# Cross-attention stage: scheduling of the GpSimd queue's per-group work against the VectorE's shared normalisation-root step

A Trainium2 kernel in raw Bass, reviewed for correctness before it was run.

## The reference

~~~python
import numpy as np
import jax
import jax.numpy as jnp
def _softmax(x, axis=-1):
    return jax.nn.softmax(x, axis=axis)
def _gelu(x):
    return jax.nn.gelu(x, approximate=True)
def _silu(x):
    return jax.nn.silu(x)
def _sigmoid(x):
    return jax.nn.sigmoid(x)
def _layernorm(x, axis=-1, eps=1e-05):
    m = jnp.mean(x, axis=axis, keepdims=True)
    v = jnp.var(x, axis=axis, keepdims=True)
    return (x - m) / jnp.sqrt(v + eps)
def _scatter_add(tgt, idx, src, axis=0):
    return tgt.at[idx].add(src)
def _segment_sum(src, seg, n):
    return jax.ops.segment_sum(src, seg, n)
kernel_name = 'mk_decoder_postln_d1_seqx_r4_3601ca'
def setup_inputs(seed: int=0):
    np.random.seed(seed)
    _w = jnp.asarray
    def _rec_inputs():
        import jax
        import jax.numpy as jnp
        _rk = jax.random.key(seed)
        x = -0.0003929 + 0.9999 * jax.random.normal(jax.random.fold_in(_rk, 1), (16, 256, 256), jnp.float32)
        _lenS = 256 - jax.random.randint(jax.random.fold_in(_rk, 7), (16,), 0, max(1, 256 // 4) + 1, jnp.int32)
        _lenS2 = 120 - jax.random.randint(jax.random.fold_in(_rk, 8), (16,), 0, max(1, 120 // 4) + 1, jnp.int32)
        _ctx_768P = jax.random.normal(jax.random.fold_in(_rk, 11), (16, 16, 192), jnp.float32)
        _ctx_768c = jax.random.dirichlet(jax.random.fold_in(_rk, 511), 0.3 * jnp.ones((16,), jnp.float32), (16, 120))
        _ctx_768t = jnp.einsum('bsk,bkd->bsd', _ctx_768c, _ctx_768P)
        _ctx_768t = _ctx_768t * jax.lax.rsqrt(jnp.mean(jnp.square(_ctx_768t)) + 1e-12) * 0.953939
        ctx_768 = -0.00055796 + 0.999787 * (_ctx_768t + 0.3 * jax.random.normal(jax.random.fold_in(_rk, 611), (16, 120, 192), jnp.float32))
        return (x, ctx_768)
    x, ctx_768 = _rec_inputs()
    def _L0_attn_setup():
        import math
        import jax, jax.numpy as jnp
        import numpy as np
        L, D, H, F = (4, 256, 16, 1024)
        HD = D // H
        EPS = 1e-05
        def get_alibi_slopes(num_heads):
            closest = 2 ** math.floor(math.log2(num_heads))
            base = 2 ** (-2 ** (-(math.log2(closest) - 3)))
            slopes = base ** np.arange(1, closest + 1)
            if closest != num_heads:
                extra_base = 2 ** (-2 ** (-(math.log2(2 * closest) - 3)))
                extra = extra_base ** np.arange(1, 2 * (num_heads - closest) + 1, 2)
                slopes = np.concatenate([slopes, extra])
            return jnp.asarray(slopes, dtype=jnp.float32)
        def build_mask(num_heads, T):
            pos = jnp.arange(T)
            dist = pos[None, :] - pos[:, None]
            alibi = get_alibi_slopes(num_heads)[:, None, None] * dist[None]
            causal = jnp.where(dist > 0, -jnp.inf, 0.0).astype(jnp.float32)
            return causal[None] + alibi
        def layer_norm(x, w, b):
            mu = jnp.mean(x, axis=-1, keepdims=True)
            var = jnp.mean(jnp.square(x - mu), axis=-1, keepdims=True)
            return (x - mu) * jax.lax.rsqrt(var + EPS) * w + b
        def mha(x, mask, Wi, bi, Wo, bo):
            B, T, _ = x.shape
            qkv = x @ Wi.T + bi
            q, k, v = jnp.split(qkv, 3, axis=-1)
            q = q.reshape(B, T, H, HD).transpose(0, 2, 1, 3)
            k = k.reshape(B, T, H, HD).transpose(0, 2, 1, 3)
            v = v.reshape(B, T, H, HD).transpose(0, 2, 1, 3)
            scores = jnp.einsum('bhqd,bhkd->bhqk', q, k) / math.sqrt(HD)
            scores = scores + mask[None]
            attn = jax.nn.softmax(scores, axis=-1)
            out = jnp.einsum('bhqk,bhkd->bhqd', attn, v)
            out = out.transpose(0, 2, 1, 3).reshape(B, T, D)
            return out @ Wo.T + bo
        key = jax.random.key(seed)
        ks = jax.random.split(key, 13)
        s = 0.02
        inp = {'x': jax.random.normal(ks[0], (2, 512, D), dtype=jnp.float32), 'in_proj_w': jax.random.normal(ks[1], (L, 3 * D, D), dtype=jnp.float32) * s, 'in_proj_b': jnp.zeros((L, 3 * D), dtype=jnp.float32), 'out_proj_w': jax.random.normal(ks[2], (L, D, D), dtype=jnp.float32) * s, 'out_proj_b': jnp.zeros((L, D), dtype=jnp.float32), 'ffn1_w': jax.random.normal(ks[3], (L, F, D), dtype=jnp.float32) * s, 'ffn1_b': jnp.zeros((L, F), dtype=jnp.float32), 'ffn2_w': jax.random.normal(ks[4], (L, D, F), dtype=jnp.float32) * s, 'ffn2_b': jnp.zeros((L, D), dtype=jnp.float32), 'ln1_w': jnp.ones((L, D), dtype=jnp.float32), 'ln1_b': jnp.zeros((L, D), dtype=jnp.float32), 'ln2_w': jnp.ones((L, D), dtype=jnp.float32), 'ln2_b': jnp.zeros((L, D), dtype=jnp.float32), 'final_w': jnp.ones((D,), dtype=jnp.float32), 'final_b': jnp.zeros((D,), dtype=jnp.float32)}
        return inp
    _L0_attn_all = _L0_attn_setup()
    _L0_attn_in = {k: v for k, v in _L0_attn_all.items() if k in ('in_proj_w', 'in_proj_b', 'out_proj_w', 'out_proj_b', 'ffn1_w', 'ffn1_b', 'ffn2_w', 'ffn2_b', 'ln1_w', 'ln1_b', 'ln2_w', 'ln2_b', 'final_w', 'final_b')}
    del _L0_attn_all
    def _L0_xattn_setup():
        import jax, jax.numpy as jnp
        import numpy as np
        IMAGE_DIM = 256
        TEXT_DIM = 192
        NUM_HEADS = 16
        HEAD_DIM = IMAGE_DIM // NUM_HEADS
        key = jax.random.key(seed)
        ks = jax.random.split(key, 14)
        B, N, M = (4, 1024, 128)
        s_img = 1.0 / np.sqrt(IMAGE_DIM)
        s_txt = 1.0 / np.sqrt(TEXT_DIM)
        s_ff = 1.0 / np.sqrt(2 * IMAGE_DIM)
        return {'x': jax.random.normal(ks[0], (B, N, IMAGE_DIM), jnp.float32), 'y': jax.random.normal(ks[1], (B, M, TEXT_DIM), jnp.float32), 'Wq': jax.random.normal(ks[2], (IMAGE_DIM, IMAGE_DIM), jnp.float32) * s_img, 'bq': jax.random.normal(ks[3], (IMAGE_DIM,), jnp.float32) * s_img, 'Wk': jax.random.normal(ks[4], (TEXT_DIM, IMAGE_DIM), jnp.float32) * s_txt, 'bk': jax.random.normal(ks[5], (IMAGE_DIM,), jnp.float32) * s_txt, 'Wv': jax.random.normal(ks[6], (TEXT_DIM, IMAGE_DIM), jnp.float32) * s_txt, 'bv': jax.random.normal(ks[7], (IMAGE_DIM,), jnp.float32) * s_txt, 'W1': jax.random.normal(ks[8], (IMAGE_DIM, 2 * IMAGE_DIM), jnp.float32) * s_img, 'b1': jax.random.normal(ks[9], (2 * IMAGE_DIM,), jnp.float32) * s_img, 'W2': jax.random.normal(ks[10], (2 * IMAGE_DIM, IMAGE_DIM), jnp.float32) * s_ff, 'b2': jax.random.normal(ks[11], (IMAGE_DIM,), jnp.float32) * s_ff}
    _L0_xattn_all = _L0_xattn_setup()
    _L0_xattn_in = {k: v for k, v in _L0_xattn_all.items() if k in ('Wq', 'bq', 'Wk', 'bk', 'Wv', 'bv', 'W1', 'b1', 'W2', 'b2')}
    del _L0_xattn_all
    def _L0_ffn_setup():
        import jax, jax.numpy as jnp
        import numpy as np
        from jax import lax
        D = 256
        H = 1024
        E = 8
        TOPK = 2
        key = jax.random.key(seed)
        ks = jax.random.split(key, 7)
        s = 0.02
        return {'x': jax.random.normal(ks[0], (2, 512, D), dtype=jnp.float32), 'W1': jax.random.normal(ks[1], (E, D, H), dtype=jnp.float32) * s, 'b1': jnp.zeros((E, H), dtype=jnp.float32), 'W2': jax.random.normal(ks[2], (E, H, D), dtype=jnp.float32) * s, 'b2': jnp.zeros((E, D), dtype=jnp.float32), 'Wr': jax.random.normal(ks[3], (D, E), dtype=jnp.float32) * s, 'br': jnp.zeros((E,), dtype=jnp.float32)}
    _L0_ffn_all = _L0_ffn_setup()
    _L0_ffn_in = {k: v for k, v in _L0_ffn_all.items() if k in ('W1', 'b1', 'W2', 'b2', 'Wr', 'br')}
    del _L0_ffn_all
    return {'x': x, 'ctx_768': ctx_768, 'L0_attn_in_proj_w': _L0_attn_in['in_proj_w'], 'L0_attn_in_proj_b': _L0_attn_in['in_proj_b'], 'L0_attn_out_proj_w': _L0_attn_in['out_proj_w'], 'L0_attn_out_proj_b': _L0_attn_in['out_proj_b'], 'L0_attn_ffn1_w': _L0_attn_in['ffn1_w'], 'L0_attn_ffn1_b': _L0_attn_in['ffn1_b'], 'L0_attn_ffn2_w': _L0_attn_in['ffn2_w'], 'L0_attn_ffn2_b': _L0_attn_in['ffn2_b'], 'L0_attn_ln1_w': _L0_attn_in['ln1_w'], 'L0_attn_ln1_b': _L0_attn_in['ln1_b'], 'L0_attn_ln2_w': _L0_attn_in['ln2_w'], 'L0_attn_ln2_b': _L0_attn_in['ln2_b'], 'L0_attn_final_w': _L0_attn_in['final_w'], 'L0_attn_final_b': _L0_attn_in['final_b'], 'L0_xattn_Wq': _L0_xattn_in['Wq'], 'L0_xattn_bq': _L0_xattn_in['bq'], 'L0_xattn_Wk': _L0_xattn_in['Wk'], 'L0_xattn_bk': _L0_xattn_in['bk'], 'L0_xattn_Wv': _L0_xattn_in['Wv'], 'L0_xattn_bv': _L0_xattn_in['bv'], 'L0_xattn_W1': _L0_xattn_in['W1'], 'L0_xattn_b1': _L0_xattn_in['b1'], 'L0_xattn_W2': _L0_xattn_in['W2'], 'L0_xattn_b2': _L0_xattn_in['b2'], 'L0_ffn_W1': _L0_ffn_in['W1'], 'L0_ffn_b1': _L0_ffn_in['b1'], 'L0_ffn_W2': _L0_ffn_in['W2'], 'L0_ffn_b2': _L0_ffn_in['b2'], 'L0_ffn_Wr': _L0_ffn_in['Wr'], 'L0_ffn_br': _L0_ffn_in['br']}
def reference(x, ctx_768, L0_attn_in_proj_w, L0_attn_in_proj_b, L0_attn_out_proj_w, L0_attn_out_proj_b, L0_attn_ffn1_w, L0_attn_ffn1_b, L0_attn_ffn2_w, L0_attn_ffn2_b, L0_attn_ln1_w, L0_attn_ln1_b, L0_attn_ln2_w, L0_attn_ln2_b, L0_attn_final_w, L0_attn_final_b, L0_xattn_Wq, L0_xattn_bq, L0_xattn_Wk, L0_xattn_bk, L0_xattn_Wv, L0_xattn_bv, L0_xattn_W1, L0_xattn_b1, L0_xattn_W2, L0_xattn_b2, L0_ffn_W1, L0_ffn_b1, L0_ffn_W2, L0_ffn_b2, L0_ffn_Wr, L0_ffn_br):
    import jax
    import jax.numpy as jnp
    def _L0_attn_ref(x, in_proj_w, in_proj_b, out_proj_w, out_proj_b, ffn1_w, ffn1_b, ffn2_w, ffn2_b, ln1_w, ln1_b, ln2_w, ln2_b, final_w, final_b):
        import math
        import jax, jax.numpy as jnp
        import numpy as np
        L, D, H, F = (4, 256, 16, 1024)
        HD = D // H
        EPS = 1e-05
        def get_alibi_slopes(num_heads):
            closest = 2 ** math.floor(math.log2(num_heads))
            base = 2 ** (-2 ** (-(math.log2(closest) - 3)))
            slopes = base ** np.arange(1, closest + 1)
            if closest != num_heads:
                extra_base = 2 ** (-2 ** (-(math.log2(2 * closest) - 3)))
                extra = extra_base ** np.arange(1, 2 * (num_heads - closest) + 1, 2)
                slopes = np.concatenate([slopes, extra])
            return jnp.asarray(slopes, dtype=jnp.float32)
        def build_mask(num_heads, T):
            pos = jnp.arange(T)
            dist = pos[None, :] - pos[:, None]
            alibi = get_alibi_slopes(num_heads)[:, None, None] * dist[None]
            causal = jnp.where(dist > 0, -jnp.inf, 0.0).astype(jnp.float32)
            return causal[None] + alibi
        def layer_norm(x, w, b):
            mu = jnp.mean(x, axis=-1, keepdims=True)
            var = jnp.mean(jnp.square(x - mu), axis=-1, keepdims=True)
            return (x - mu) * jax.lax.rsqrt(var + EPS) * w + b
        def mha(x, mask, Wi, bi, Wo, bo):
            B, T, _ = x.shape
            qkv = x @ Wi.T + bi
            q, k, v = jnp.split(qkv, 3, axis=-1)
            q = q.reshape(B, T, H, HD).transpose(0, 2, 1, 3)
            k = k.reshape(B, T, H, HD).transpose(0, 2, 1, 3)
            v = v.reshape(B, T, H, HD).transpose(0, 2, 1, 3)
            scores = jnp.einsum('bhqd,bhkd->bhqk', q, k) / math.sqrt(HD)
            scores = scores + mask[None]
            attn = jax.nn.softmax(scores, axis=-1)
            out = jnp.einsum('bhqk,bhkd->bhqd', attn, v)
            out = out.transpose(0, 2, 1, 3).reshape(B, T, D)
            return out @ Wo.T + bo
        T = x.shape[1]
        mask = build_mask(H, T)
        for i in range(L):
            xn = layer_norm(x, ln1_w[i], ln1_b[i])
            x = x + mha(xn, mask, in_proj_w[i], in_proj_b[i], out_proj_w[i], out_proj_b[i])
            xn = layer_norm(x, ln2_w[i], ln2_b[i])
            h = jax.nn.gelu(xn @ ffn1_w[i].T + ffn1_b[i], approximate=False)
            x = x + (h @ ffn2_w[i].T + ffn2_b[i])
        return layer_norm(x, final_w, final_b)
    def _L0_xattn_ref(x, y, Wq, bq, Wk, bk, Wv, bv, W1, b1, W2, b2):
        import jax, jax.numpy as jnp
        import numpy as np
        IMAGE_DIM = 256
        TEXT_DIM = 192
        NUM_HEADS = 16
        HEAD_DIM = IMAGE_DIM // NUM_HEADS
        B, N, _ = x.shape
        M = y.shape[1]
        q = (x @ Wq + bq).reshape(B, N, NUM_HEADS, HEAD_DIM)
        k = (y @ Wk + bk).reshape(B, M, NUM_HEADS, HEAD_DIM)
        v = (y @ Wv + bv).reshape(B, M, NUM_HEADS, HEAD_DIM)
        scale = 1.0 / np.sqrt(HEAD_DIM)
        scores = jnp.einsum('bnhd,bmhd->bhnm', q, k) * scale
        attn = jax.nn.softmax(scores, axis=-1)
        out = jnp.einsum('bhnm,bmhd->bnhd', attn, v).reshape(B, N, IMAGE_DIM)
        h = jax.nn.relu(out @ W1 + b1)
        return h @ W2 + b2
    def _L0_ffn_ref(x, W1, b1, W2, b2, Wr, br):
        import jax, jax.numpy as jnp
        import numpy as np
        from jax import lax
        D = 256
        H = 1024
        E = 8
        TOPK = 2
        B, S, _ = x.shape
        xf = x.reshape(-1, D)
        logits = xf @ Wr + br
        topv, _ = lax.top_k(logits, TOPK)
        thresh = topv[:, TOPK - 1:TOPK]
        masked = jnp.where(logits >= thresh, logits, -jnp.inf)
        weights = jax.nn.softmax(masked, axis=-1)
        h = jax.nn.gelu(jnp.einsum('td,edh->eth', xf, W1) + b1[:, None, :], approximate=False)
        expert_out = jnp.einsum('eth,ehd->etd', h, W2) + b2[:, None, :]
        out = jnp.einsum('etd,te->td', expert_out, weights)
        return out.reshape(B, S, D)
    x = _layernorm(x + _L0_attn_ref(x, L0_attn_in_proj_w, L0_attn_in_proj_b, L0_attn_out_proj_w, L0_attn_out_proj_b, L0_attn_ffn1_w, L0_attn_ffn1_b, L0_attn_ffn2_w, L0_attn_ffn2_b, L0_attn_ln1_w, L0_attn_ln1_b, L0_attn_ln2_w, L0_attn_ln2_b, L0_attn_final_w, L0_attn_final_b), axis=-1)
    x = _layernorm(x + _L0_xattn_ref(x, ctx_768, L0_xattn_Wq, L0_xattn_bq, L0_xattn_Wk, L0_xattn_bk, L0_xattn_Wv, L0_xattn_bv, L0_xattn_W1, L0_xattn_b1, L0_xattn_W2, L0_xattn_b2), axis=-1)
    x = _layernorm(x + _L0_ffn_ref(x, L0_ffn_W1, L0_ffn_b1, L0_ffn_W2, L0_ffn_b2, L0_ffn_Wr, L0_ffn_br), axis=-1)
    return x
_drawn_inputs = setup_inputs
def setup_inputs(seed=0):
    import zlib
    import numpy as np
    out = dict(_drawn_inputs(seed))
    spreads = {'L0_attn_in_proj_b': (0.0, 0.1),
     'L0_attn_out_proj_b': (0.0, 0.1),
     'L0_attn_ffn1_b': (0.0, 0.1),
     'L0_attn_ffn2_b': (0.0, 0.1),
     'L0_attn_ln1_w': (1.0, 0.6),
     'L0_attn_ln1_b': (0.0, 0.603),
     'L0_attn_ln2_w': (1.0, 0.6),
     'L0_attn_ln2_b': (0.0, 0.519),
     'L0_attn_final_w': (1.0, 0.2),
     'L0_attn_final_b': (0.0, 0.1),
     'L0_ffn_b1': (0.0, 0.318),
     'L0_ffn_b2': (0.0, 0.1),
     'L0_ffn_br': (0.0, 0.1)}
    factors = {'L0_xattn_bq': 4.662, 'L0_xattn_bk': 8.0}
    for name, (base, spread) in spreads.items():
        noise = np.random.default_rng([zlib.crc32(name.encode()), seed]).standard_normal(out[name].shape)
        drawn = base * np.exp(spread * noise) if base else spread * noise
        out[name] = jnp.asarray(drawn.astype(out[name].dtype))
    for name, factor in factors.items():
        out[name] = (out[name] * factor).astype(out[name].dtype)
    return out
~~~

## The kernel before

This version passed the check below.

Parts that the change does not touch are left out, as marked.

~~~python
from contextlib import ExitStack
import concourse.bass as bass
from concourse import mybir
ALU = mybir.AluOpType
ACT = mybir.ActivationFunctionType
AX = mybir.AxisListType
F32 = mybir.dt.float32
F16 = mybir.dt.float16
BF16 = mybir.dt.bfloat16
P = 128
D = 256
KD = D // P
B, T = 16, 256
N_TOK = B * T
GT = 512
NG = N_TOK // GT
TT = GT // P
GB = GT // T
L = 4
H, HD = 16, 16
F = 1024
KF = F // P
C = 4
S, E_CTX = 120, 192
F2 = 512
KF2 = F2 // P
E = 8
EPS = 1e-5
WS = 64.0
R_MAX = 63
# ... lines 31 to 56 left out
NEWTON = 3
NORM_STEPS = 2 * TT + 3 + 3 * NEWTON
# ... lines 59 to 117 left out
class CrossStart:
    LAG = 5
    NORMS = 3
    SPLITS = ((0, 3 * KD * D), (3 * KD * D, 3 * KD * D + KD * F2), (3 * KD * D + KD * F2, 3 * KD * D + 2 * KD * F2 + KD * E))
    def __init__(self, sb, sem, shared, dram):
# ... lines 123 to 147 left out
        self.stats_in = [sig(f"stats{i}", TT) for i in range(self.NORMS)]
        self.rooted = sig("rooted", n + 3 + 3 * NEWTON)
        self.zf, self.mix, self.z1 = sig("zf", TT), sig("mix", 3), sig("z1", TT)
    def load_constants(self, sp):
# ... lines 152 to 181 left out
    def joint_root(self, dve, n):
        stats, mean_var, var, square, slope, half, root, rooted = (
            self.stats, self.mean_var, self.var, self.square, self.slope, self.half, self.root, self.rooted)
        for i, g in enumerate((n, n - 1, n - self.LAG)):
            if 0 <= g < NG:
                dve.wait_ge(self.stats_in[i].sem, self.stats_in[i].after(g))
                part_from_wait(dve, self.shared["dve_gate"])
        for t in range(self.NORMS * TT):
            dve.bn_aggr(mean_var[:, t, :], stats[:, t, :]).then_inc(rooted.sem, 1)
        k = self.NORMS * TT
        dve.wait_ge(rooted.sem, rooted.after(n, k))
        dve.tensor_scalar(var[:, :], mean_var[:, :, 1], EPS, None, ALU.add).then_inc(rooted.sem, 1)
        dve.wait_ge(rooted.sem, rooted.after(n, k + 1))
        dve.tensor_scalar(half[:, :], var[:, :].bitcast(mybir.dt.int32), 1, None, ALU.logical_shift_right)\
           .then_inc(rooted.sem, 1)
        dve.wait_ge(rooted.sem, rooted.after(n, k + 2))
        dve.tensor_scalar(root[0][:, :].bitcast(mybir.dt.int32), half[:, :], -1.0, float(0x5F3759DF),
                          ALU.mult, ALU.add).then_inc(rooted.sem, 1)
        for i in range(NEWTON):
            k += 3
            y, new = root[i % 2], root[(i + 1) % 2]
            dve.wait_ge(rooted.sem, rooted.after(n, k))
            dve.tensor_tensor(square[:, :], y[:, :], y[:, :], ALU.mult).then_inc(rooted.sem, 1)
            dve.wait_ge(rooted.sem, rooted.after(n, k + 1))
            dve.scalar_tensor_tensor(slope[:, :], square[:, :], -0.5, var[:, :], ALU.mult, ALU.mult)\
               .then_inc(rooted.sem, 1)
            dve.wait_ge(rooted.sem, rooted.after(n, k + 2))
            dve.scalar_tensor_tensor(new[:, :], slope[:, :], 1.5, y[:, :], ALU.add, ALU.mult)\
               .then_inc(rooted.sem, 1)
    def scale_tiles(self, dve, i, n, src, out, done):
        rstd = self.root[NEWTON % 2]
        dve.wait_ge(self.rooted.sem, self.rooted.after(n))
        for t in range(TT):
            at = i * TT + t
# ... lines 216 to 240 left out
def decoder(nc, sb, sem, psum, shared, dram):
    x, ident, ident16, QS, KS, VS = (shared[k] for k in ("x", "ident", "ident16", "QS", "KS", "VS"))
    W, M, SC, O = psum["W"], psum["M"], psum["S"], psum["O"]
    start = shared["start"]
    END_OF = L * NG - 1
    CH = 512
    PARTS = {"qkv": range(0, 3), "o": range(3, 4), "f1": range(4, 8), "f2": range(8, 12)}
    NCH = 12
    assert KD * (3 * D + D + F) + KF * D == CH * NCH and KD * 3 * D == 3 * CH and KD * F == 4 * CH
    NRAW = 4
# ... lines 251 to 261 left out
    AHEAD_COLS = 8
    qbias = sb("qbias", [P, 2], F32)
    COL = {"qkb": 0, "ln1w": 4, "ln1b": 6, "ln2w": 8, "ln2b": 10, "f1b": 12}
    HALF = P // 2
# ... lines 266 to 269 left out
    QK = shared["QK"]
    qk32 = shared["qk32"]
    mx, mrow, PR, OTs, oT = (shared[k] for k in ("mx", "mrow", "PR", "OTs", "oT"))
    SQ = 32
    BL = GT // SQ
# ... lines 275 to 292 left out
    ST = 3
# ... lines 294 to 308 left out
    R = len(W)
    READERS = {
# ... lines 311 to 314 left out
    ROUND = {"T1": 1, "QK": 1, "MT0": 1, "MT1": 1, "V": 0, "MT2": 0, "MT3": 0, "OP": -1,
# ... lines 316 to 326 left out
    PRE, HEAD, SECOND = tiles_of(True, False, False, False), tiles_of(True, True, False, False), \
        tiles_of(True, True, True, False)
    STEADY, LAST = tiles_of(True, True, True, True), tiles_of(False, True, True, True)
    TAIL, END = tiles_of(False, False, True, True), tiles_of(False, False, False, True)
    BEFORE = {id(PRE): [], id(HEAD): [PRE], id(SECOND): [HEAD], id(STEADY): [SECOND, STEADY],
# ... lines 332 to 902 left out
    def _(dve):
        for s in (w_lo, qb_ready, ln1_steps, z1, xl1, mx_in, turned_in, rd_in, on_in, joined, ol, xo, ln2_steps, z2, xl2, y_x, h_l[1],
                  *start.stats_in, start.rooted, start.zf, start.z1):
            dve.sem_inc(s.sem, s.credit())
        dve.wait_ge(value_cols_in, 16)
# ... lines 908 to 1170 left out
def cross(nc, sb, sem, psum, shared, dram):
    x, ident, ident16, QS, KS, VS = (shared[k] for k in ("x", "ident", "ident16", "QS", "KS", "VS"))
    W, M, SC, O = psum["W"], psum["M"], psum["S"], psum["O"]
# ... lines 1174 to 1203 left out
    CH = GB
    CS = 4 * S
# ... lines 1206 to 1216 left out
    A = first_weight_blocks(shared)
    A_ORDER = (2, 1, 4, 7, 5, 6, 3)
# ... lines 1219 to 1223 left out
    R = len(W)
    READERS = {"T1": [(xh1, 1), (xl1, 1)], "V": [(v_f, GB)], "QK": [(qk_f, 1), (qk_h, 1)], "MT": [(mrow_in, 1)],
# ... lines 1226 to 1229 left out
    BODIES = range(-4, NG + 3)
    ORDER = (
# ... lines 1232 to 1236 left out
    TILES = [(stage, n + off, k) for n in BODIES for stage, off, k in ORDER if has(n + off)]
    AT = {tile: i for i, tile in enumerate(TILES)}
# ... lines 1239 to 1691 left out
    def _(dve):
# ... lines 1693 to 1708 left out
                              M.rearrange("p (r x) -> p r x", r=2)[:, :, 0:CS].rearrange("p r (i q k) -> p r i q k", i=2, q=2),
                              AX.X, ALU.max, negate=True).then_inc(mx_in.sem, 1)
        def outputs(n, t):
            dve.wait_ge(OS_ps.sem, OS_ps.after(n, t + 1))
            if t == 0:
                dve.wait_ge(OT_ps.sem, OT_ps.after(n - 1))
            bank = work("OS", n, t)[:, :].rearrange("p (h d) -> p h d", h=H)
            dve.reciprocal(rden[:, t, :], bank[:, :, HD]).then_inc(rd_in.sem, 1)
            dve.wait_ge(rd_in.sem, rd_in.after(n, t + 1))
            dve.tensor_tensor(On[:, t, :].rearrange("p (h d) -> p h d", h=H), bank[:, :, 0:HD],
                              rden[:, t, :].unsqueeze(2).to_broadcast([P, H, HD]), ALU.mult)\
               .then_inc(on_in.sem, 1)
        def outputs_low(n, k):
            dve.wait_ge(oh.sem, oh.after(n, k + 1))
            dve.scalar_tensor_tensor(oT[1][:, k, :], work("OT", n, k)[:, :], value_col[k], oT[0][:, k, :],
                                     ALU.add, ALU.subtract).then_inc(ol.sem, 1)
        def residual(n, k):
            if k == 0:
                dve.wait_ge(z1b.sem, z1b.after(n))
            dve.wait_ge(Y_ps.sem, Y_ps.after(n, k + 1))
            part = x[:, bass.ds(n * TT + 2 * k, 2), :].rearrange("p t d -> p (t d)")
            dve.scalar_tensor_tensor(part, work("Y", n, k)[:, :], 1.0 / WS, part, ALU.mult, ALU.add)\
               .then_inc(y_in.sem, 1)
        def last_stats(n):
            dve.wait_ge(y_in.sem, y_in.after(n))
            start.tile_stats(dve, 2, start.x_tiles(n))
        def last_scaled(n):
            start.scale_tiles(dve, 2, n + start.LAG, start.x_tiles(n), start.x_tiles(n), z2)
        def last_low(n, k):
            dve.wait_ge(xf2.sem, xf2.after(n, k + 1))
            dve.tensor_tensor(xT[1][1][:, k, :], work("T2", n, k)[:, :], xT[1][0][:, k, :], ALU.subtract)\
               .then_inc(xl2.sem, 1)
        def router_chosen(n):
            dve.wait_ge(R_ps.sem, R_ps.after(n))
            dve.scalar_tensor_tensor(logit[:, :, :], work("R", n, 0)[:, 0:TT * E].rearrange("p (t e) -> p t e", t=TT),
                                     1.0 / WS, router_bias.unsqueeze(1).to_broadcast([P, TT, E]),
                                     ALU.mult, ALU.add).then_inc(route.sem, 1)
            dve.wait_ge(route.sem, route.after(n, 1))
            part_from_wait(dve, shared["dve_gate"])
            for t in range(TT):
                dve.max(top[:, t, :], logit[:, t, :]).then_inc(route.sem, 1)
            dve.wait_ge(route.sem, route.after(n, TT + 1))
            dve.tensor_tensor(less[:, :, :], logit[:, :, :], top[:, :, 0:1].to_broadcast([P, TT, E]), ALU.subtract)\
               .then_inc(route.sem, 1)
            dve.tensor_tensor(chosen[:, :, :], logit[:, :, :], top[:, :, 1:2].to_broadcast([P, TT, E]), ALU.is_ge)\
               .then_inc(route.sem, 1)
        def router_weights(n):
            dve.wait_ge(route.sem, route.after(n, TT + 3))
            dve.wait_ge(powers.sem, powers.after(n))
            dve.tensor_tensor(power[:, :, :], power[:, :, :], chosen[:, :, :], ALU.mult).then_inc(route.sem, 1)
            dve.wait_ge(route.sem, route.after(n, TT + 4))
            dve.tensor_reduce(total[:, :], power[:, :, :], AX.X, ALU.add).then_inc(route.sem, 1)
            dve.wait_ge(route.sem, route.after(n, TT + 5))
            dve.reciprocal(total[:, :], total[:, :]).then_inc(route.sem, 1)
            dve.wait_ge(route.sem, route.after(n, TT + 6))
            dve.tensor_tensor(power[:, :, :], power[:, :, :], total[:, :].unsqueeze(2).to_broadcast([P, TT, E]),
                              ALU.mult).then_inc(route.sem, 1)
            dve.wait_ge(route.sem, route.after(n, TT + 7))
            for scale, dst in ((1.0, weight), (1.0 / WS, weight_ws)):
                for t in range(TT):
                    dve.tensor_scalar(dst[:, :].rearrange("p (e n) -> p n e", e=E)[:, bass.ds(n * TT + t, 1), :],
                                      power[:, t:t + 1, :], scale, None, ALU.mult)
        def first_weights_low(p):
            i = A_ORDER.index(p)
            dve.wait_ge(s_e_hi, i + 1)
            dve.scalar_tensor_tensor(expert_half(shared, 1)[:, p - 1, :], A[p], WS, expert_half(shared, 0)[:, p - 1, :],
                                     ALU.mult, ALU.subtract).then_inc(s_e_lo, 1)
        def first_weights_sum(p):
            dve.wait_ge(s_e_raw[0], 16)
            i = (7, 5, 6, 3).index(p)
            if i > 0:
                dve.wait_ge(s_e_sum, i)
            if p in (6, 3):
                dve.wait_ge(s_e_lo, {6: 2, 3: 1}[p])
            first_weight_sum(dve, A, p).then_inc(s_e_sum, 1)
        for n in BODIES:
            if has(n):
                maxima(n, 0, 1)
            if n == NG + 2:
                first_weights_sum(6)
            if has(n - 3):
                last_low(n - 3, 0)
            if has(n + 2) and n + 2 > 1:
                start.first_scaled(dve, n + 2)
            if has(n - 3):
                last_low(n - 3, 1)
            if n == NG + 2:
                first_weights_sum(3)
                first_weights_low(5)
            if n == NG + 1:
                for p in A_ORDER[0:3]:
                    first_weights_low(p)
            if has(n - 2):
                residual(n - 2, 0)
            if n == NG + 1:
                first_weights_sum(7)
                first_weights_sum(5)
            if has(n + 3) and n + 3 > 2:
                start.first_stats(dve, n + 3)
            if has(n):
                maxima(n, 1, 0)
            if has(n - 2):
                residual(n - 2, 1)
            if has(n - 1):
                outputs(n - 1, 0)
            if has(n):
                maxima(n, 1, 1)
            if has(n + 1):
                sum_low(n + 1, 0)
            if has(n - 3):
                router_chosen(n - 3)
            if has(n - 1):
                outputs(n - 1, 1)
            if has(n):
                maxima(n, 2, 0)
            if has(n - 1):
                outputs(n - 1, 2)
                outputs(n - 1, 3)
            if has(n):
                maxima(n, 2, 1)
            if has(n + 1):
                sum_low(n + 1, 1)
            if has(n - 1):
                outputs_low(n - 1, 0)
                outputs_low(n - 1, 1)
            if has(n):
                maxima(n, 3, 0)
            if has(n - 2):
                last_stats(n - 2)
            if has(n + 2) and n + 2 > 0:
                start.sum_stats(dve, n + 2)
            if has(n):
                maxima(n, 3, 1)
            if 1 < n + 3 < NG + start.LAG:
                start.joint_root(dve, n + 3)
            if has(n - 2):
                last_scaled(n - 2)
            if has(n + 2) and n + 2 > 0:
                sum_scaled(n + 2)
            if has(n + 1):
                maxima(n + 1, 0, 0)
            if n == 0:
                start.outputs_low(dve)
            if has(n - 3):
                router_weights(n - 3)
    @block.gpsimd
    def _(pool):
        for s in (ctx_l, qk_l, h_l, z1b):
            pool.sem_inc(s.sem, s.credit())
        pool.wait_ge(s_const, 16 * 3)
        def add_bias(n):
            pool.wait_ge(z1.sem, z1.after(n))
            pool.tensor_tensor(x[:, bass.ds(n * TT, TT), :], z[1][:, :, :], row["b2"].unsqueeze(1)
                               .to_broadcast([P, TT, D]), ALU.add).then_inc(z1b.sem, 1)
        def context_low(n):
            pool.wait_ge(ctx_h.sem, ctx_h.after(n))
            pool.tensor_tensor(ctx[n % 2][1][:, :, :], ctx32[:, :, :], ctx[n % 2][0][:, :, :], ALU.subtract)\
                .then_inc(ctx_l.sem, 1)
        def hidden_low(n, m):
            pool.wait_ge(h_h.sem, h_h.after(n, m + 1))
            pool.wait_ge(h_f.sem, h_f.after(n, m + 1))
            if m == 0:
                pool.wait_ge(Y_ps.sem, Y_ps.after(n - 1))
            pool.tensor_tensor(hT[1][:, m, :], h32[:, m, :], hT[0][:, m, :], ALU.subtract).then_inc(h_l.sem, 1)
        def first_pair_sum(p):
            if p == 5:
                pool.wait_ge(O_ps.sem, O_ps.after(NG - 1))
                pool.wait_ge(shared["first_x"], 16)
            wait(pool, x_sum, 0, X_SUM[p] - 1)
            if p == 6:
                wait(pool, x_lo[1], 0, 1)
            if p == 4:
                wait(pool, x_lo[0], 0, 2)
            pair_sum(pool, B, p).then_inc(x_sum.sem, 1)
        def first_pair_low(p):
            wait(pool, x_hi, 0, X_AT[p])
            pool.tensor_tensor(xB[1][:, p - 1, :], B[p], xB[0][:, p - 1, :], ALU.subtract)\
                .then_inc(x_lo[0 if p in X_LOW[0] else 1].sem, 1)
        def query_key_low(n, m):
            pool.wait_ge(qk_h.sem, qk_h.after(n, m + 1))
            pool.wait_ge(qk_f.sem, qk_f.after(n, m + 1))
            if m % 2 == 0:
                pool.wait_ge(heads_in[m // 2].sem, heads_in[m // 2].after(n - 1))
            width = GT if m % 2 == 0 else GB * S
            pool.tensor_tensor(QK[1][:, m, 0:width], qk32[:, m % 2, 0:width], QK[0][:, m, 0:width],
                               ALU.subtract).then_inc(qk_l.sem, 1)
        for n in BODIES:
            if has(n) and n > 1:
                start.add_first(pool, n, 0)
            if has(n) and n > 1:
                start.add_first(pool, n, 1)
                start.add_first(pool, n, 2)
            if n == NG + 2:
                first_pair_sum(5)
                first_pair_sum(7)
            if has(n - 3):
                hidden_low(n - 3, 0)
            if has(n - 1):
                query_key_low(n - 1, 0)
                query_key_low(n - 1, 1)
                add_bias(n - 1)
            if has(n - 3):
                hidden_low(n - 3, 1)
                hidden_low(n - 3, 2)
                hidden_low(n - 3, 3)
            if n == NG + 2:
                for p in (3, 1, 2):
                    first_pair_low(p)
                first_pair_sum(6)
                first_pair_sum(4)
                for p in (5, 7, 6, 4):
                    first_pair_low(p)
            if has(n - 1):
                query_key_low(n - 1, 2)
                query_key_low(n - 1, 3)
            if has(n):
                context_low(n)
    block_ctx.close()
def expert_raw(shared, i):
    return shared["PR"][i].rearrange("p s n -> p (s n)")[:, 0:KD * F]
QUARTER = F // 2
assert QUARTER == GT
def blocks_of(at):
    return {(k, c): at[:, k, c * QUARTER:(c + 1) * QUARTER] for k in range(KD) for c in range(2)}
PRODUCTS = 7
def first_weight_blocks(shared):
    own = blocks_of(expert_raw(shared, 0).rearrange("p (k n) -> p k n", k=KD))
    s3 = shared["PR"][0].rearrange("p s n -> p (s n)")[:, KD * F:KD * F + QUARTER]
    return {1: own[0, 0], 2: own[1, 0], 4: own[1, 1], 5: own[0, 1], 6: own[0, 0], 3: own[1, 0], 7: s3}
def first_weight_sum(engine, A, p):
    out, a, b, op = {7: (A[7], A[1], A[5], ALU.subtract), 5: (A[5], A[5], A[4], ALU.add),
                     6: (A[6], A[5], A[1], ALU.subtract), 3: (A[3], A[2], A[6], ALU.subtract)}[p]
    return engine.tensor_tensor(out, a, b, op)
X_ORDER = (1, 2, 5, 3, 7, 6, 4)
X_AT = {p: i + 1 for i, p in enumerate(X_ORDER)}
X_SUM = {5: 1, 7: 2, 6: 3, 4: 4}
X_LOW = ((1, 2, 5), (3, 7, 6, 4))
def pair_blocks(shared):
    own = blocks_of(shared["stage"])
    t1 = shared["PR"][0].rearrange("p s n -> p (s n)")[:, KD * F + QUARTER:KD * F + 2 * QUARTER]
    return {1: own[0, 0], 2: own[1, 0], 3: own[1, 1], 5: t1, 7: own[0, 1], 6: own[1, 1], 4: own[1, 0]}
def pair_sum(engine, B, p):
    out, a, b = {5: (B[5], B[7], B[1]), 7: (B[7], B[3], B[7]), 6: (B[6], B[3], B[5]), 4: (B[4], B[2], B[6])}[p]
    return engine.tensor_tensor(out, a, b, ALU.subtract)
def first_pair_half(shared, h):
    at = shared["spare"][:, :].bitcast(F16)[:, h * PRODUCTS * GT:(h + 1) * PRODUCTS * GT]
    return at.rearrange("p (i n) -> p i n", i=PRODUCTS)
def expert_half(shared, h):
    at = (shared["QS"], shared["KS"])[h].rearrange("p j n -> p (j n)")[:, 0:PRODUCTS * QUARTER]
    return at.rearrange("p (i n) -> p i n", i=PRODUCTS)
def experts(nc, sb, sem, banks, shared, dram, out):
    x, weight, weight_ws = shared["x"], shared["expert_weight"], shared["expert_weight_ws"]
    HB, YB = banks[0:4], banks[4:8]
    NP, NI = NG // 2, KF // 2
    ROUNDS = E * NP * NI
    PT = 2 * TT
    w1 = [[expert_half(shared, h) for h in range(2)], [sb(f"e_w1_{h}", [P, PRODUCTS, QUARTER], F16) for h in range(2)]]
    w2_even = shared["VS16"].rearrange("p (h k n) -> p h k n", h=2, k=KF)
    w2 = [[w2_even[:, h] for h in range(2)], [sb(f"e_w2_{h}", [P, KF, D], F16) for h in range(2)]]
    w2_raw = expert_raw(shared, 1).rearrange("p (k n) -> p k n", k=KF)
    A = first_weight_blocks(shared)
    stage = shared["stage"]
    B = pair_blocks(shared)
    own_x = [sb(f"e_xB{h}", [P, NP - 1, PRODUCTS, GT], F16) for h in range(2)]
    xB = [[first_pair_half(shared, h), *(own_x[h][:, p] for p in range(NP - 1))] for h in range(2)]
    b1 = sb("e_b1", [P, E, KF], F32)
    b2 = [sb(f"e_b2_{i}", [P, 1, D], F32) for i in range(2)]
    PLACE = ((0, 0), (1, 1), (0, 1), (1, 0))
    h32 = [sb(f"e_h32_{i}", [P, 4, GT], F32) for i in range(2)]
    common = sb("e_common", [P, GT], F32)
    scaled = sb("e_scaled", [P, D], F32)
    hT = [[sb(f"e_hT{i}_{h}", [P, 2, 2 * GT], F16) for h in range(2)] for i in range(2)]
    z = stage.rearrange("p k (a d) -> p (k a) d", d=D)
    stats, mean_var = sb("e_stats", [P, PT, 6], F32), sb("e_mean_var", [P, PT, 2], F32)
    var, square, slope = (sb(f"e_{name}", [P, PT], F32) for name in ("var", "square", "slope"))
    half_bits = sb("e_half_bits", [P, PT], mybir.dt.int32)
    root = [sb(f"e_root{i}", [P, PT], F32) for i in range(2)]
    shift = sb("e_shift", [P, PT], F32)
    def count(name, per, unit=1, of=None):
        return Count(None if of else sem("e_" + name), per, unit, shared["spent"][of] if of else None)
    s_b1, b2_in = sem("e_b1_in"), [count(f"b2_in{i}", 1, 16) for i in range(2)]
    raw_in = [count(f"raw_in{i}", 1, 16) for i in range(2)]
    w_sum, w1_hi, w1_lo = count("w_sum", 4), count("w1_hi", PRODUCTS), count("w1_lo", PRODUCTS)
    w2_hi, w2_lo, first_lo = count("w2_hi", 4), count("w2_lo", 4), count("first_lo", 7)
    stage_in, x_sum, x_hi = count("stage_in", 1, 16), count("x_sum", 4), count("x_hi", PRODUCTS)
    x_lo = [count(f"x_lo{i}", len(X_LOW[i])) for i in range(2)]
    P_ps, snap, added = count("P_ps", PRODUCTS, of="H_ps"), count("snap", 1), count("added", 7)
    h_f, h_h, h_l = (count(name, 4, of=name) for name in ("h_f", "h_h", "h_l"))
    Y_ps, y_x = count("Y_ps", PT // 2, of="Y_ps"), count("y_x", PT, of="y_x")
    bias_x, bias_last = count("bias_x", PT, of="xo"), count("bias_last", 2 * PT, of="xf2")
    NORM = 2 * PT + 3 + 3 * NEWTON + 1
    steps, z_in, z_out = count("steps", NORM), [count(None, TT, of=f"z{i + 1}") for i in range(2)], count("z_out", 2, 16)
    P_ORDER = (1, 2, 6, 7, 5, 3, 4)
    P_AT = {p: i + 1 for i, p in enumerate(P_ORDER)}
    SUM_OF = {2: 1, 6: 2, 7: 3, 5: 5, 3: 6, 4: 7}
    BLOCK_SUM = (1, 5, 6, 7)
    def bank_of(r, p):
        return HB[(r * PRODUCTS + P_AT[p] - 1) % len(HB)]
    T_ORDER = tuple(range(TT, PT)) + tuple(range(TT))
    A_ORDER = (2, 1, 4, 5, 6, 3, 7)
    A_AT = {p: i + 1 for i, p in enumerate(A_ORDER)}
    A_SUM = {7: 1, 5: 2, 6: 3, 3: 4}
    def place(r):
        return r // (NP * NI), r // NI % NP, r % NI
    def y_bank(tile):
        return YB[tile // 2][:, tile % 2 * D:(tile % 2 + 1) * D]
    block_ctx = ExitStack()
    block = block_ctx.enter_context(nc.Block())
    @block.sync
    def _(sp):
        sp.dma_start(b1[:, :, :], dram["expert_b1"]).then_inc(s_b1, 16)
        def load_bias(e):
            wait(sp, bias_x, (e - 2) * NP + NP - 1)
            sp.dma_start(b2[e % 2][:, 0, :], dram["expert_b2"][e * D:(e + 1) * D].partition_broadcast(P))\
              .then_inc(b2_in[e % 2].sem, 16)
        def load_first(e):
            if e == 1:
                wait(sp, first_lo, 0, 3)
            else:
                wait(sp, w1_lo, e - 2)
            sp.dma_start(expert_raw(shared, 0), dram["expert_weights"][e, :, 0:KD * F]).then_inc(raw_in[0].sem, 16)
        def load_second(e):
            if e == 1:
                wait(sp, first_lo, 0)
            else:
                wait(sp, w2_lo, e - 2)
            sp.dma_start(expert_raw(shared, 1), dram["expert_weights"][e, :, KD * F:]).then_inc(raw_in[1].sem, 16)
        def load_pair(p):
            for s in x_lo:
                wait(sp, s, p - 2)
            sp.dma_start(stage[:, :, :], dram["xT_f32"][:, :, p * 2 * GT:(p + 1) * 2 * GT]).then_inc(stage_in.sem, 16)
        load_pair(1)
        load_bias(0)
        load_bias(1)
        load_first(1)
        load_second(1)
        load_pair(2)
        load_pair(3)
        for e in range(2, E):
            load_first(e)
            load_second(e)
            load_bias(e)
        rows = out.rearrange("b t d -> (b t) d")
        for p in range(NP):
            for g in (1, 0):
                wait(sp, z_in[1 - g], p)
                at = (2 * p + g) * GT
                sp.dma_start(rows[at:at + GT].rearrange("(t p) d -> p t d", p=P), z[:, g * TT:(g + 1) * TT, :])\
                  .then_inc(z_out.sem, 16)
        sp.wait_ge(z_out.sem, z_out.upto(NP - 1))
    @block.tensor
    def _(pe):
        def product(r, p):
            e, pair, i = place(r)
            if e == 0 and i == 0:
                of = 0 if p in X_LOW[0] else 1
                wait(pe, x_lo[of], pair - 1, X_LOW[of].index(p) + 1)
            if i == 0 and pair == 0:
                if e > 0:
                    wait(pe, w1_lo, e - 1, A_AT[p])
                elif p in (6, 7, 3):
                    wait(pe, first_lo, 0, (6, 7, 3).index(p) + 1)
            before = r * PRODUCTS + P_AT[p] - 1 - len(HB)
            of, was = before // PRODUCTS, P_ORDER[before % PRODUCTS]
            if was == 1:
                wait(pe, snap, of)
            else:
                wait(pe, added, of, SUM_OF[was])
            for n, (a, b) in enumerate(((0, 0), (0, 1), (1, 0))):
                last = pe.matmul(bank_of(r, p), w1[e % 2][a][:, p - 1, i * P:(i + 1) * P], xB[b][pair][:, p - 1, :],
                                 start=n == 0, stop=n == 2)
            last.then_inc(P_ps.sem, 1)
        def outputs(r, u):
            if r < 0:
                return
            e, pair, i = place(r)
            tile = T_ORDER[u]
            if i == 0:
                wait(pe, y_x, r // NI - 1, (u | 1) + 1)
                if u == 0 and pair == 0:
                    if e > 0:
                        wait(pe, w2_lo, e - 1)
                    else:
                        wait(pe, first_lo, 0)
            if u % TT == 0:
                wait(pe, h_l, r, 3 if u == 0 else 4)
            for f in range(2):
                for n, (a, b) in enumerate(((0, 0), (0, 1), (1, 0))):
                    last = pe.matmul(y_bank(tile), hT[r % 2][a][:, f, tile * P:(tile + 1) * P],
                                     w2[e % 2][b][:, i + f * NI, :], start=i == f == n == 0 and u % 2 == 0,
                                     stop=i == NI - 1 and f == 1 and n == 2 and u % 2 == 1)
            if i == NI - 1 and u % 2 == 1:
                last.then_inc(Y_ps.sem, 1)
        for r in range(ROUNDS):
            product(r, 1)
            product(r, 2)
            product(r, 6)
            outputs(r - 1, 0)
            product(r, 7)
            outputs(r - 1, 1)
            product(r, 5)
# ... lines 2110 to 2378 left out
def build(nc, dram, out):
    with ExitStack() as ctx:
        def sem(name):
            return ctx.enter_context(nc.semaphore(name))
        def sb(name, shape, dt):
            return ctx.enter_context(nc.sbuf_tensor(name, shape, dt))
        M, SC = (ctx.enter_context(nc.psum_tensor(name, [P, 2 * GT], F32)) for name in ("maxima_pair", "scores_pair"))
        rest = [ctx.enter_context(nc.psum_tensor(f"bank{i}", [P, GT], F32)) for i in range(4)]
# ... lines 2387 to 2400 left out
        dram = {**dram, "xT_f32": nc.dram_tensor("xT_f32", (P, KD, N_TOK), F32, kind="Internal").ap()}
        with ExitStack() as att:
            def sa(name, shape, dt):
                return att.enter_context(nc.sbuf_tensor(name, shape, dt))
# ... lines 2405 to 2418 left out
            with ExitStack() as own:
                decoder(nc, lambda *a: own.enter_context(nc.sbuf_tensor(*a)), sem, psum, shared, dram)
            with ExitStack() as own:
                cross(nc, lambda *a: own.enter_context(nc.sbuf_tensor(*a)), sem, psum, shared, dram)
        with ExitStack() as own:
            experts(nc, lambda *a: own.enter_context(nc.sbuf_tensor(*a)), sem, banks, shared, dram, out)
# ... lines 2425 to 2484 left out
def kernel(**inputs):
# ... lines 2486 to 2490 left out
    for name, a in {**laid_out(inputs), **constants()}.items():
        a = np.ascontiguousarray(a)
        arrays[f"in_{name}"] = a
        dram[name] = nc.dram_tensor(f"in_{name}", a.shape, mybir.dt.from_np(a.dtype), kind="ExternalInput").ap()
    out = nc.dram_tensor("out", (B, T, D), F32, kind="ExternalOutput").ap()
# ... lines 2496 to 2499 left out
~~~

## The change

In the cross-attention stage GpSimd adds the FFN output bias to a whole group with a two-input `tensor_tensor`, which reads SBUF through the interface it shares with VectorE. VectorE meanwhile runs `joint_root`, a chain of small dependent operations that serves three layer norms at once. The change makes GpSimd wait for the root step's `rooted` count, under the guard VectorE uses for that step, before it issues `add_bias`. The long addition then starts behind the short chain instead of delaying it, and the arithmetic is unchanged.

~~~diff
--- before.py
+++ after.py
@@ -1905,8 +1905,11 @@
                 hidden_low(n - 3, 0)
             if has(n - 1):
                 query_key_low(n - 1, 0)
                 query_key_low(n - 1, 1)
+            if 1 < n + 3 < NG + start.LAG:
+                pool.wait_ge(start.rooted.sem, start.rooted.after(n + 3))
+            if has(n - 1):
                 add_bias(n - 1)
             if has(n - 3):
                 hidden_low(n - 3, 1)
                 hidden_low(n - 3, 2)
~~~

## The check

The check is the build for the chip, then a run in the instruction-level simulator with its race detector on. The run must end, and the outputs must be finite and agree with the reference within bounds. The ways it can end:

A. it passes
B. a data race: two accesses to the same memory (SBUF, PSUM or DRAM) that nothing orders, a PSUM bank conflict among them
C. a semaphore race: a wait that different increments can meet, or an increment or clear that is not ordered with a wait and can change what the wait sees
D. deadlock or hang: instructions wait on each other for ever, whether the build finds the cycle, the simulator stops, or the run times out
E. NaN or inf turns up in an output or on the way
F. wrong values: finite, but they differ from the reference by more than the check allows
G. a read of memory that was never written or still holds another tile's data, or an access out of bounds
H. the build refuses the kernel: no space, an operand or instruction that the hardware rules do not allow, or a check of the builder such as low-precision accumulation
I. the chip stops the program with an error

## The review, before the run

The change adds no write and no increment. It adds one wait to the GpSimd queue, so the main question is whether that wait can always be met.

**Who raises `rooted`.** Only VectorE does: the `credit()` at the start of its decoder queue, then `joint_root`. Its per-group count is `n + 3 + 3 * NEWTON`, which is 24 if the hidden `n` is `NORMS * TT` = 12. In VectorE body b the call is `start.joint_root(dve, n + 3)`, so `rooted.after(b + 3)` is reached near the end of VectorE body b. The new guard `1 < n + 3 < NG + start.LAG` is the same as VectorE's. Every awaited group therefore does get its increments, and the totals match.

**Do the body numbers of the two queues mean the same moment?** They do not.
- VectorE body b runs `start.first_scaled(dve, n + 2)` and later `start.sum_stats(dve, n + 2)`. Between them GpSimd must run `add_first` for group b+2, because the second norm takes statistics of x plus the first norm's output (`mix`, three steps).
- GpSimd calls `start.add_first(pool, n, ...)` with plain `n`. Group b+2 is thus served in GpSimd body b+2.
- The other work agrees. GpSimd makes `query_key_low(n - 1, ...)` while VectorE makes `maxima(n + 1, 0, 0)` near the end of a body. `hidden_low(n - 3, ...)` feeds the Y matmuls that `residual(n - 2, ...)` reads.

GpSimd's index runs one to two bodies ahead of VectorE's for the same moment.

**Tracing the wait, with NG = 8.**
- GpSimd bodies −4 to −2: n + 3 is at most 1, so there is no wait.
- GpSimd body −1 waits for `rooted.after(2)`, from VectorE body −1. That needs `sum_stats(1)`. `add_first(1)` belongs to the decoder, since this block only adds n > 1. The wait can be met.
- GpSimd body 0 waits for `rooted.after(3)`, from VectorE body 0. `joint_root(3)` waits on `stats_in[1].after(2)`, raised by `sum_stats(2)`. That needs `add_first(2)`, which GpSimd issues in its body 2, behind this very wait.

That is a cycle: GpSimd body 0 → `joint_root(3)` → `sum_stats(2)` → `add_first(2)` → GpSimd body 2 → GpSimd body 0.

A second cycle should close even earlier on the VectorE side. VectorE body −1 ends with `maxima(0, 0, 0)`, which needs group 0's scores. Those rest on `context_low(0)`, placed after the new wait in GpSimd body 0, and on `query_key_low(0, ...)` in GpSimd body 1.

**Can anything break the cycle?** The wait sits outside `if has(n - 1)`, so body 0 executes it even though it has no `add_bias` to do. `credit()` raises a semaphore's base for earlier groups; it cannot stand in for a later group's 24 steps, because VectorE's own waits on `rooted` use the same `after`. Nothing else produces `mix` for group 2 in this block. The bodies of `sum_stats` and `add_first` are hidden, but the reference's data flow forces this order. A wait on `n + 1` would have matched the offset between the queues.

**Checked and found safe.**
- Data hazards: a wait only adds order. `z1` → `add_bias` → `z1b` → `residual` keeps its waits.
- Semaphore race: `rooted` has one in-order producer, and the new wait asks for a whole group's count.
- Last body: at n = NG + 2, n + 3 = 13 is not below 13, so nothing waits for a group that never comes.
- Shapes, dtypes, space, PSUM banks and numerics are untouched, and `wait_ge` on GpSimd is already used throughout.

The least trustworthy place is `start.rooted.after(n + 3)` on the GpSimd queue. The run should stop with GpSimd in body 0, VectorE starved, and the other queues waiting behind them.

A 3%, B 0.5%, C 1.5%, D 94%, E 0.2%, F 0.3%, G 0.2%, H 0.2%, I 0.1%.

Forecast: D.

## The result

The version deadlocked.

~~~text
DeadlockException: Deadlock detected!
simulate(): machine quiescent with 18 timeline(s) still parked — deadlock:
  core 0 I-33328: parked on SemWait { wait: SyncWait { sync_type: semaphore, id: 190, ant_name: Some("c_ctx_l"), wait_mode: sem_ge_imm, wait_value: Some(2), wait_reg: None }, receive_overhead_ns: 0 }
  core 0 I-33678: parked on DeviceAcquire { device: Engine { engine: PE, component: WAIT_STAGE }, role: OTHER, parts: DeviceParts { mask: 65535, mode: 0 } }
  core 0 I-33678: parked on SemWait { wait: SyncWait { sync_type: semaphore, id: 190, ant_name: Some("c_ctx_l"), wait_mode: sem_ge_imm, wait_value: Some(2), wait_reg: None }, receive_overhead_ns: 29 }
  core 0 I-33679: parked on DeviceAcquire { device: Engine { engine: PE, component: WAIT_STAGE }, role: OTHER, parts: DeviceParts { mask: 65535, mode: 0 } }
  core 0 I-33680: parked on DeviceAcquire { device: Engine { engine: PE, component: WAIT_STAGE }, role: OTHER, parts: DeviceParts { mask: 65535, mode: 0 } }
  core 0 I-33681: parked on DeviceAcquire { device: Engine { engine: PE, component: WAIT_STAGE }, role: OTHER, parts: DeviceParts { mask: 65535, mode: 0 } }
  core 0 I-33682: parked on DeviceAcquire { device: Engine { engine: PE, component: WAIT_STAGE }, role: OTHER, parts: DeviceParts { mask: 65535, mode: 0 } }
  core 0 I-33683: parked on DeviceAcquire { device: Engine { engine: PE, component: WAIT_STAGE }, role: OTHER, parts: DeviceParts { mask: 65535, mode: 0 } }
  core 0 I-33686: parked on DeviceAcquire { device: Engine { engine: PE, component: WAIT_STAGE }, role: OTHER, parts: DeviceParts { mask: 65535, mode: 0 } }
  core 0 I-36914: parked on SemWait { wait: SyncWait { sync_type: semaphore, id: 193, ant_name: Some("c_QK_ps"), wait_mode: sem_ge_imm, wait_value: Some(6), wait_reg: None }, receive_overhead_ns: 8 }
  core 0 I-36916: parked on DeviceAcquire { device: Engine { engine: Activation, component: WAIT_STAGE }, role: OTHER, parts: DeviceParts { mask: 65535, mode: 0 } }
  core 0 I-37915: parked on SemWait { wait: SyncWait { sync_type: semaphore, id: 185, ant_name: Some("c_z1b"), wait_mode: sem_ge_imm, wait_value: Some(2), wait_reg: None }, receive_overhead_ns: 11 }
  core 0 I-39218: parked on SemWait { wait: SyncWait { sync_type: semaphore, id: 116, ant_name: Some("c_rooted"), wait_mode: sem_ge_imm, wait_value: Some(120), wait_reg: None }, receive_overhead_ns: 8 }
  Core 0: PL waits for DVE, DVE waits for PL.
[cut]
~~~

## The repair

A later version passed the same check. Against the failing version:

~~~diff
--- before.py
+++ after.py
@@ -1900,20 +1900,20 @@
                 start.add_first(pool, n, 2)
             if n == NG + 2:
                 first_pair_sum(5)
                 first_pair_sum(7)
             if has(n - 3):
                 hidden_low(n - 3, 0)
             if has(n - 1):
                 query_key_low(n - 1, 0)
                 query_key_low(n - 1, 1)
-            if 1 < n + 3 < NG + start.LAG:
-                pool.wait_ge(start.rooted.sem, start.rooted.after(n + 3))
+            if has(n - 1) and n + 1 < NG + start.LAG:
+                pool.wait_ge(start.rooted.sem, start.rooted.after(n + 1))
             if has(n - 1):
                 add_bias(n - 1)
             if has(n - 3):
                 hidden_low(n - 3, 1)
                 hidden_low(n - 3, 2)
                 hidden_low(n - 3, 3)
             if n == NG + 2:
                 for p in (3, 1, 2):
                     first_pair_low(p)
~~~

## Why

The fault is one index. `pool.wait_ge(start.rooted.sem, start.rooted.after(n + 3))` uses VectorE's `n + 3`, but the two queues do not number their bodies alike.

**What `rooted` counts.** One `joint_root` call makes 12 `bn_aggr` increments, 3 for the start of the root and 3 for each of 3 Newton steps. That is 24. The dump shows GpSimd waiting on `c_rooted` for 120, which is 5 × 24. The body of `credit()` is left out. If it adds one group, 120 is `rooted.after(3)`, which GpSimd asks for in its body 0. `c_ctx_l` at 2 then means group 0. This agrees, because `context_low(0)` stands at the end of GpSimd body 0, behind the new wait.

**Where VectorE stands.** It waits for `c_z1b` at 2, which on the same reading means `add_bias(0)`. The printed waiter, `dve.wait_ge(z1b.sem, z1b.after(n))` in `residual`, cannot be this one.
- `residual(g, 0)` runs in VectorE body g + 2, after roots up to g + 4.
- A GpSimd wait still unmet would then be in body g + 2 or later, past `add_bias(g)` in body g + 1.

So the waiter is in a left-out line. The likely one is `sum_scaled`. `add_bias` waits for `z1` and reads `z[1]`, which has no second buffer, so scaling group g must wait for `add_bias(g - 1)`. `sum_scaled(1)` runs in VectorE body −1, after `joint_root(2)`.

**Code order on VectorE:** body −1 `joint_root(2)`, then `sum_scaled(1)`; body 0 `joint_root(3)`.

**Code order on GpSimd:** body −1 wait for root 2 (met); body 0 wait for root 3, then `context_low(0)`; body 1 `add_bias(0)`.

GpSimd in body 0 waits for `joint_root(3)`. That call stands behind `sum_scaled(1)`, which on this reading waits for `add_bias(0)`. `add_bias(0)` stands behind GpSimd's wait. This is the tool's "PL waits for DVE, DVE waits for PL." PE on `c_ctx_l` and the Activation engine on `c_QK_ps` are starved behind it.

**The repair.** Replacing `after(n + 3)` with `after(n + 1)` cures the cycle.
- GpSimd body b now waits for `joint_root(b + 1)`, which VectorE runs in body b − 2, before `sum_scaled(b)` in that same body.
- `sum_scaled(b)` is the step that needs `add_bias(b - 1)`, so the holder comes before the waiter.
- For b from 2 to 7, `joint_root(b + 1)` needs `sum_stats(b)`, and so `add_first(b)`. GpSimd issues that at the top of body b, before the wait.

It does not merely silence the check: the wait stays and can be met.

In the new guard, `n + 1 < NG + start.LAG` is always true where `has(n - 1)` holds. There n + 1 is at most 9, against 13, reading the hidden `has` as 0 to NG − 1. `has(n - 1)` drops bodies with no `add_bias`. It would not cure the cycle alone: with `n + 3`, GpSimd body 1 would wait for root 4 ahead of `add_bias(0)` (not run). By the same order `n + 2` would also lock (not run).

The evidence does not settle the text of the left-out `z1b` wait or the exact credit.

## On a chip

It would hang on a chip too. "Trainium Architecture — The Big Picture" describes engines with separate instruction streams that synchronise only through semaphores, and here each of two queues waits for an increment that stands behind the other's wait. "Debugging Trainium Hangs" lists an unsatisfiable set of semaphore waits as a cause of kernel hangs, reported as an execute timeout; no chip run is shown.

## The review in hindsight

The deciding step was right. The review did not stop at the matching guards: it asked "Do the body numbers of the two queues mean the same moment?" and lined up `add_first(pool, n, ...)` with `sum_stats(dve, n + 2)`. That put the stop in GpSimd body 0 on `rooted.after(3)`, which 120 fits, and led to the `n + 1` that the repair uses.

The path back was incomplete. The review named cycles through `add_first(2)` and through `maxima(0, 0, 0)`. Both follow from the code order, but on the reading above VectorE stopped before either, on `z1b`. The line "`z1` → `add_bias` → `z1b` → `residual` keeps its waits" is true of `residual`, but the review named no other waiter on `z1b`. The other wait is in a left-out line. Still, `add_bias` is printed reading `z[1][:, :, :]` with no parity, so whatever refills that buffer must wait for it. That gives a shorter cycle, through the very instruction the change delays. The `context_low(0)` it used for its second cycle does appear in the dump, as PE parked on `c_ctx_l`.

## What to carry to other kernels

When a wait is added to one engine's queue for a signal from another, do not copy the loop index or the guard. Write down which trip of each queue serves the same data, then check that the awaited increment comes, in the producer's code order, before anything that needs work placed behind the new wait. Count the release of single-buffered operands among those needs, since the writer of the next group waits for the reader that has been held back. A guard that makes totals match shows that the awaited increments are in the producer's code, not that the producer can reach them while the new wait holds.
